# A change to a kernel

A Trainium2 kernel in Tile. Each change is traced through the code before it is run; then its result is given, and at the end why.

## The reference

~~~python
import numpy as np
import jax
import jax.numpy as jnp
def _softmax(x, axis=-1):
    return jax.nn.softmax(x, axis=axis)
def _gelu(x):
    return jax.nn.gelu(x, approximate=True)
def _silu(x):
    return jax.nn.silu(x)
def _sigmoid(x):
    return jax.nn.sigmoid(x)
def _layernorm(x, axis=-1, eps=1e-5):
    m = jnp.mean(x, axis=axis, keepdims=True)
    v = jnp.var(x, axis=axis, keepdims=True)
    return (x - m) / jnp.sqrt(v + eps)
def _scatter_add(tgt, idx, src, axis=0):
    return tgt.at[idx].add(src)
def _segment_sum(src, seg, n):
    return jax.ops.segment_sum(src, seg, n)
kernel_name = 'mk_rec_standalone_d1_rec_eca47e'
def setup_inputs(seed: int = 0):
    np.random.seed(seed)
    _w = jnp.asarray
    def _rec_inputs():
        import jax
        import jax.numpy as jnp
        _rk = jax.random.key(seed)
        r_x = -0.000520686 + 1.00062 * jax.random.normal(jax.random.fold_in(_rk, 1), (4096, 32, 16), jnp.float32)
        return r_x
    r_x = _rec_inputs()
    def _L0_rec_setup():
        import jax, jax.numpy as jnp
        import numpy as np
        EPS = 1e-05
        ROWS, FIELDS, EMB = (4096, 32, 16)
        def _batchnorm(h, gamma, beta):
            mean = jnp.mean(h, axis=(0, 2), keepdims=True)
            var = jnp.var(h, axis=(0, 2), keepdims=True)
            return (h - mean) * jax.lax.rsqrt(var + EPS) * gamma[None, :, None] + beta[None, :, None]
        def _cin_layer(out, x, W, b, gamma, beta):
            r, _, e = x.shape
            h = jnp.einsum('rne,rfe->rnfe', out, x).reshape(r, -1, e)
            h = jnp.einsum('rce,oc->roe', h, W) + b[None, :, None]
            return _batchnorm(h, gamma, beta)
        key = jax.random.key(seed)
        k = jax.random.split(key, 5)
        x = jax.random.normal(k[0], (ROWS, FIELDS, EMB), dtype=jnp.float32)
        W1 = jax.random.normal(k[1], (128, 1024), dtype=jnp.float32) * (1.0 / np.sqrt(1024))
        b1 = jax.random.normal(k[2], (128,), dtype=jnp.float32) * 0.01
        W2 = jax.random.normal(k[3], (128, 2048), dtype=jnp.float32) * (1.0 / np.sqrt(2048))
        b2 = jax.random.normal(k[4], (128,), dtype=jnp.float32) * 0.01
        g1 = jnp.ones((128,), jnp.float32)
        beta1 = jnp.zeros((128,), jnp.float32)
        g2 = jnp.ones((128,), jnp.float32)
        beta2 = jnp.zeros((128,), jnp.float32)
        return {'x': x, 'W1': W1, 'b1': b1, 'g1': g1, 'beta1': beta1, 'W2': W2, 'b2': b2, 'g2': g2, 'beta2': beta2}
    _L0_rec_all = _L0_rec_setup()
    _L0_rec_in = {k: v for k, v in _L0_rec_all.items() if k in ('W1', 'b1', 'g1', 'beta1', 'W2', 'b2', 'g2', 'beta2', )}
    del _L0_rec_all
    return {
        "r_x": r_x,
        "L0_rec_W1": _L0_rec_in["W1"],
        "L0_rec_b1": _L0_rec_in["b1"],
        "L0_rec_g1": _L0_rec_in["g1"],
        "L0_rec_beta1": _L0_rec_in["beta1"],
        "L0_rec_W2": _L0_rec_in["W2"],
        "L0_rec_b2": _L0_rec_in["b2"],
        "L0_rec_g2": _L0_rec_in["g2"],
        "L0_rec_beta2": _L0_rec_in["beta2"],
    }
def reference(r_x, L0_rec_W1, L0_rec_b1, L0_rec_g1, L0_rec_beta1, L0_rec_W2, L0_rec_b2, L0_rec_g2, L0_rec_beta2):
    import jax
    import jax.numpy as jnp
    def _L0_rec_ref(x, W1, b1, g1, beta1, W2, b2, g2, beta2):
        import jax, jax.numpy as jnp
        import numpy as np
        EPS = 1e-05
        ROWS, FIELDS, EMB = (4096, 32, 16)
        def _batchnorm(h, gamma, beta):
            mean = jnp.mean(h, axis=(0, 2), keepdims=True)
            var = jnp.var(h, axis=(0, 2), keepdims=True)
            return (h - mean) * jax.lax.rsqrt(var + EPS) * gamma[None, :, None] + beta[None, :, None]
        def _cin_layer(out, x, W, b, gamma, beta):
            r, _, e = x.shape
            h = jnp.einsum('rne,rfe->rnfe', out, x).reshape(r, -1, e)
            h = jnp.einsum('rce,oc->roe', h, W) + b[None, :, None]
            return _batchnorm(h, gamma, beta)
        h1 = _cin_layer(x, x, W1, b1, g1, beta1)
        out, direct1 = (h1[:, :64], h1[:, 64:])
        direct2 = _cin_layer(out, x, W2, b2, g2, beta2)
        agg = jnp.concatenate([direct1, direct2], axis=1)
        return agg.sum(axis=-1)
    y = _L0_rec_ref(r_x, L0_rec_W1, L0_rec_b1, L0_rec_g1, L0_rec_beta1, L0_rec_W2, L0_rec_b2, L0_rec_g2, L0_rec_beta2)
    return y
~~~

## The kernel

This version passes the check below.

~~~python
from contextlib import ExitStack, nullcontext
import concourse.bass as bass
import concourse.tile as tile
from concourse import mybir
from concourse._compat import with_exitstack
FP = mybir.dt.float32
AF = mybir.ActivationFunctionType
ALU = mybir.AluOpType
AX = mybir.AxisListType
P = 128
ROWS, FIELDS, EMB = 4096, 32, 16
SITES = ROWS * EMB
HALF = SITES // 2
T = 512
NC = HALF // T
NT = 2 * NC
RT = T // EMB
KEEP = 64
EPS = 1e-5
WRAP = 48
GROUP = 8
SG = 20
LAST = 4
STAGES = (3, 0, 1, 2)
DIFF = 16
BEGIN = 4
FIRST = 2
ENDING = 4
@with_exitstack
def tile_cin(ctx: ExitStack, tc: tile.TileContext, xa, xb, xr, xd_in, w1, w1_left, w2, bn, out):
    nc = tc.nc
    const = ctx.enter_context(tc.tile_pool(name="const", bufs=1))
    dram = ctx.enter_context(tc.tile_pool(name="dram", bufs=1, space=bass.MemoryType.DRAM))
    sums = ctx.enter_context(tc.tile_pool(name="sums", bufs=1))
    spool = ctx.enter_context(tc.tile_pool(name="spool", bufs=2))
    epool = ctx.enter_context(tc.tile_pool(name="epool", bufs=2))
    bpool = ctx.enter_context(tc.tile_pool(name="bpool", bufs=2))
    apool = ctx.enter_context(tc.tile_pool(name="apool", bufs=6))
    psum = ctx.enter_context(tc.tile_pool(name="psum", bufs=6, space=bass.MemoryType.PSUM))
    factors = ctx.enter_context(tc.tile_pool(name="factors", bufs=2, space=bass.MemoryType.PSUM))
    low, high = slice(0, KEEP), slice(KEEP, P)
    def load_bn():
        bn_sb = const.tile([P, 6], FP, tag="bn", name="bn_sb")
        nc.scalar.dma_start(bn_sb, bn)
        return bn_sb
    eps = const.tile([P, 1], FP, tag="eps", name="eps")
    nc.vector.memset(eps, EPS)
    class Stats:
        def __init__(self, name, tiles, more):
            self.name = name
            full, rest = divmod(tiles - LAST, SG)
            self.sizes = [SG] * full + [rest] * (rest > 0) + [LAST]
            n = len(self.sizes)
            self.groups = const.tile([P, n + more, 3], FP, tag=f"groups{name}", name=f"groups{name}")
            self.more = self.groups[:, n:]
            for g, size in enumerate(self.sizes):
                nc.vector.memset(self.groups[:, g, 0:1], float(size * T))
            self.group = self.at = 0
        def add(self, h):
            if self.at == 0:
                self.stats = spool.tile([P, SG, 6], FP, tag=f"stats{self.name}", name=f"stats{self.name}")
            nc.vector.bn_stats(self.stats[:, self.at, :], h)
            self.at += 1
            if self.at == self.sizes[self.group]:
                group = self.groups[:, self.group]
                nc.vector.bn_aggr(group[:, 1:3], self.stats[:, : self.at].rearrange("p a b -> p (a b)"))
                nc.vector.tensor_scalar(group[:, 2:3], group[:, 2:3], float(self.at * T), None, ALU.mult)
                self.at = 0
                self.group += 1
    class ScaleShift:
        def __init__(self, ss, rows, groups, gamma, beta, factor=1.0):
            self.groups = groups.rearrange("p a b -> p (a b)")[rows]
            self.gamma, self.beta, self.factor, self.ss = gamma[rows], beta[rows], factor, ss[rows]
            mv = const.tile([P, 2], FP, tag="mv", name="mv")
            columns = (const.tile([P, 1], FP, tag=tag, name=tag) for tag in ("sd", "ve", "mean", "r", "c", "rg"))
            self.mv = mv[rows]
            self.sd, self.half_ve, self.mean, self.r, self.c, self.rg = (column[rows] for column in columns)
            self.eps = eps[rows]
        def moments(self):
            return nc.vector.bn_aggr(self.mv, self.groups)
        def root(self):
            return nc.scalar.activation(self.sd, self.mv[:, 1:2], AF.Sqrt, bias=self.eps)
        def negatives(self):
            nc.vector.tensor_scalar(self.half_ve, self.mv[:, 1:2], EPS, -0.5, ALU.add, ALU.mult)
            return nc.vector.tensor_scalar(self.mean, self.mv[:, 0:1], -self.factor, None, ALU.mult)
        def inverse(self):
            nc.vector.reciprocal(self.r, self.sd)
            return nc.vector.tensor_scalar(self.c, self.r, self.r, self.half_ve, ALU.mult, ALU.mult)
        def scaled(self):
            return nc.scalar.activation(self.rg, self.r, AF.Identity, scale=self.gamma)
        def results(self):
            nc.vector.tensor_scalar(self.ss[:, 0:1], self.c, 1.5, self.rg, ALU.add, ALU.mult)
            return nc.vector.tensor_scalar(self.ss[:, 1:2], self.mean, self.ss[:, 0:1], self.beta, ALU.mult, ALU.add)
        def all(self):
            for step in (self.moments, self.root, self.negatives, self.inverse, self.scaled, self.results):
                step()
    def load_a(c, i):
        a = apool.tile([P, 2 * T], FP, tag="a", name="a")
        nc.sync.dma_start(a, hs[c][16 * i : 16 * (i + 1), :].unsqueeze(1).to_broadcast([16, 8, 2 * T]))
        return a
    def load_b(c):
        b = bpool.tile([P, 4, T], FP, tag="b", name="b")
        at = xb.offset + 2 * c * WRAP * T
        nc.sync.dma_start(b, bass.AP(xb.tensor, at, [[0, 16], [4 * T, 8], [1, 4 * T]]))
        return b
    def load_bx(c):
        bx = bpool.tile([P, 4, T], FP, tag="bx", name="bx")
        at = xb.offset + ((2 * c + 1) * WRAP + 2) * T
        nc.sync.dma_start(bx[:, 2:4], bass.AP(xb.tensor, at, [[0, 16], [4 * T, 8], [1, 2 * T]]))
        d = diffs[c // DIFF][c % DIFF * 8 : (c % DIFF + 1) * 8, :]
        to = bx[:, 0:2].rearrange("p q t -> p (q t)")
        nc.sync.dma_start(to, d.unsqueeze(0).to_broadcast([16, 8, 2 * T]))
        return bx
    def load_x(g, k):
        nc.sync.dma_start(xs[:, k], xd_in[2 * g + k])
    def negate(part):
        x = xs[:, 0, part * T : (part + 1) * T]
        return nc.scalar.activation(x, x, AF.Identity, scale=-1.0)
    def difference(part):
        to = slice(part * T // 2, (part + 1) * T // 2)
        return nc.vector.tensor_reduce(xd[:, to], xs[:, :, to].rearrange("p k t -> p t k"), AX.X, ALU.add)
    def store_difference(g):
        return nc.scalar.dma_start(diffs[g], xd)
    EARLY = []
    for g in range(NC // DIFF):
        at = 8 + 24 * g
        EARLY += [(at + 3 * k, lambda g=g, k=k: load_x(g, k)) for k in range(2)]
        EARLY += [(at + 12 + 2 * k, lambda k=k: negate(k)) for k in range(2)]
        EARLY += [(at + 16 + 2 * k, lambda k=k: difference(k)) for k in range(4)]
        EARLY += [(at + 23, lambda g=g: store_difference(g))]
    early = []
    EARLY += [(65, lambda: early.append(load_b(0))), (73, lambda: early.append(load_bx(0)))]
    EARLY += [(88 + 8 * k, lambda i=i: early.append(load_a(0, i))) for k, i in enumerate(STAGES)]
    loads = []
    def loaded(c):
        if c == 0:
            b, bx, *a = early
        else:
            with tc.issue_after(loads[-1].ins):
                b, bx = load_b(c), load_bx(c)
                a = [load_a(c, i) for i in STAGES]
        return dict(zip(STAGES, a)), b, bx
    lasts = {}
    def queue(engine, make):
        with tc.issue_after(lasts[engine].ins) if engine in lasts else nullcontext():
            lasts[engine] = make()
        return lasts[engine]
    ones = epool.tile([P, T], FP, tag="ed", name="ones")
    nc.vector.memset(ones, 1.0)
    begun = factors.tile([P, T], FP, tag="f", name="begun")
    for _ in range(BEGIN):
        nc.tensor.matmul(begun, ones[:, :P], ones, start=True, stop=True)
    select = bpool.tile([KEEP, 4, 16, 8], FP, tag="b", name="select")
    nc.gpsimd.memset(select, 1.0)
    nc.gpsimd.affine_select(
        out=select,
        in_=select,
        pattern=[[-16, 4], [-1, 16], [0, 8]],
        compare_op=ALU.is_equal,
        fill=0.0,
        base=0,
        channel_multiplier=1,
    )
    spread = const.tile([KEEP, P], FP, tag="spread", name="spread")
    block = const.tile([KEEP, 4], FP, tag="block", name="block")
    hs = [dram.tile([KEEP, 2 * T], FP, tag=f"h{c}", name=f"h{c}") for c in range(NC)]
    diffs = [dram.tile([P, 2 * T], FP, tag=f"x{g}", name=f"x{g}") for g in range(NC // DIFF)]
    d1 = sums.tile([P, ROWS // 2], FP, tag="sum", name="d1")
    stats1 = Stats(1, NT - ENDING, 2 * ENDING)
    ss1 = const.tile([P, 2], FP, tag="ss1", name="ss1")
    with ExitStack() as one:
        lpool = one.enter_context(tc.tile_pool(name="lpool", bufs=5))
        rpool = one.enter_context(tc.tile_pool(name="rpool", bufs=1))
        opool = one.enter_context(tc.tile_pool(name="opool", bufs=2))
        kpool = one.enter_context(tc.tile_pool(name="kpool", bufs=3))
        xpool = one.enter_context(tc.tile_pool(name="xpool", bufs=1))
        zpool = one.enter_context(tc.tile_pool(name="zpool", bufs=4))
        wpool = one.enter_context(tc.tile_pool(name="wpool", bufs=1))
        xs = bpool.tile([P, 2, 2 * T], FP, tag="bx", name="xs")
        xd = xpool.tile([P, 2 * T], FP, tag="xd", name="xd")
        def load_rem(g):
            r = rpool.tile([P, 2 * T], FP, tag="r", name="r")
            with tc.issue_after(loads[-1].ins) if loads else nullcontext():
                nc.sync.dma_start(r, bass.AP(xr.tensor, xr.offset + g * P * 2 * T, [[2 * T, P], [1, 2 * T]]))
            return r
        def load_main(t):
            a = lpool.tile([P, 2 * T], FP, tag="a", name="a")
            b = lpool.tile([P, 2 * T], FP, tag="b", name="b")
            nc.sync.dma_start(
                a, bass.AP(xa.tensor, xa.offset + t * FIELDS * 2 * T, [[2 * T, FIELDS], [0, 4], [1, 2 * T]])
            )
            at_b = bass.AP(xb.tensor, xb.offset + (t * WRAP + 2) * T, [[T, FIELDS], [4 * T, 4], [1, 2 * T]])
            loads.append((nc.sync if t > 0 else nc.scalar).dma_start(b, at_b))
            return a, b
        w1_sb = wpool.tile([P, 6, P], FP, tag="w1", name="w1_sb")
        w1_both = zpool.tile([P, 2, 4, P], FP, tag="z", name="w1_both")
        left_both = zpool.tile([P, 2, 2, P], FP, tag="z", name="left_both")
        w2_sb = const.tile([P, 16, P], FP, tag="w2", name="w2_sb")
        s_sb = const.tile([P, 4, 4, 2, KEEP], FP, tag="s", name="s_sb")
        neg_sb = const.tile([P, 2, 2, KEEP], FP, tag="neg", name="neg_sb")
        def combine_weights():
            w = w2_sb.rearrange("p (i j) o -> p i j o", j=4)
            a11, a21, a12, a22 = (w[:, :, j : j + 2, m] for j in (0, 2) for m in (low, high))
            s1, s2, s3, s4 = (s_sb[:, k] for k in range(4))
            minus = []
            for q in range(2):
                minus.append((neg_sb[:, q, 0], a21[:, STAGES[0], q], a11[:, STAGES[0], q], ALU.subtract))
                nc.vector.tensor_scalar(neg_sb[:, q, 1], a21[:, STAGES[0], q], -1.0, None, ALU.mult)
            for to, x, y, op in (
                (s1, a21, a22, ALU.add),
                (s2, s1, a11, ALU.subtract),
                (s3, a11, a21, ALU.subtract),
                (s4, a12, s2, ALU.subtract),
                *minus,
            ):
                nc.vector.tensor_tensor(to, x, y, op)
        pss = {}
        eds = {}
        evictions = []
        kept = {}
        def finish(t):
            c, half = divmod(t, 2)
            ps = pss.pop(t)
            to = slice(half * KEEP, (half + 1) * KEEP)
            if half == 0:
                eds[c] = epool.tile([P, T], FP, tag="ed", name="ed")
                kept[c] = kpool.tile([KEEP, 2 * T], FP, tag="h", name="kept")
            ed = eds[c]
            e = opool.tile([P, T], FP, tag="e", name="e")
            nc.scalar.activation(e, ps, AF.Identity, bias=b1)
            stats1.add(e)
            h = kept[c]
            nc.scalar.activation(h[:, half * T : (half + 1) * T], ps[:KEEP, :], AF.Identity, bias=b1[:KEEP])
            if half == 1:
                nc.scalar.dma_start(hs[c], kept.pop(c))
            done = nc.scalar.activation(ed[to, :], ps[KEEP:, :], AF.Identity, bias=b1[KEEP:])
            if half == 1:
                sum_direct(c)
            return done
        def sum_direct(c):
            return nc.vector.tensor_reduce(
                d1[:, c * RT : (c + 1) * RT],
                eds.pop(c).rearrange("p (r e) -> p r e", e=EMB),
                AX.X,
                ALU.add,
            )
        def multiply_leftovers(zr, r):
            return nc.vector.tensor_tensor(zr, r[:, :T], r[:, T:], ALU.mult)
        def leftovers(r):
            zr = rpool.tile([P, T], FP, tag="zr", name="zr")
            multiply_leftovers(zr, r)
            return zr
        def bank(t):
            pool, tag = (psum, "ps") if t % GROUP < 6 else (factors, "f")
            return pool.tile([P, T], FP, tag=tag, name="ps")
        def ends_with_leftovers(t):
            return t % GROUP >= 4 or t < FIRST
        def add_leftovers(t, zr):
            for k in range(4):
                rows = slice(32 * k, 32 * (k + 1))
                last = ends_with_leftovers(t + k)
                w = w1_sb[rows, 4 + (t + 4) % GROUP // 4, :]
                nc.tensor.matmul(pss[t + k], w, zr[rows, :], start=not last, stop=last)
        def multiply_main(z, a, b, k):
            n = k.stop - k.start
            return nc.vector.tensor_tensor(
                z[:, k],
                a.rearrange("p (a t) -> p a t", a=2)[:, k].unsqueeze(2).to_broadcast([P, n, 2, T]),
                b.rearrange("p (b t) -> p b t", b=2).unsqueeze(1).to_broadcast([P, n, 2, T]),
                ALU.mult,
            )
        def multiply_chunk(z, a, b, k, j):
            to = slice(k * T, (k + 1) * T), slice(j * T, (j + 1) * T)
            return nc.vector.tensor_tensor(z[:, k, j], a[:, to[0]], b[:, to[1]], ALU.mult)
        ending = NT - ENDING
        main = [load_main(0)]
        nc.sync.dma_start(w1_both, w1)
        bn_sb = load_bn()
        b1, g1, beta1, b2, g2, beta2 = (bn_sb[:, k : k + 1] for k in range(6))
        nc.scalar.activation(const.tile([P, 1], FP, tag="sd", name="table"), eps, AF.Sqrt)
        main += [load_main(t) for t in range(1, FIRST)]
        nc.sync.dma_start(left_both, w1_left)
        for k in (slice(1, 2), slice(2, 4)):
            nc.gpsimd.tensor_tensor(w1_sb[:, k], w1_both[:, 0, k], w1_both[:, 1, k], ALU.add)
        nc.gpsimd.tensor_tensor(w1_sb[:, 4:], left_both[:, 0], left_both[:, 1], ALU.add)
        r = load_rem(0)
        for t in range(NT - ENDING):
            s = t % GROUP
            if s == 1 and t > 1 or t == 3:
                r = load_rem(t // GROUP + 1)
            if FIRST <= t + 1 < NT:
                main.append(load_main(t + 1))
            if s == 0 and t > 0:
                zr = leftovers(r)
            z = zpool.tile([P, 2, 2, T], FP, tag="z", name="z")
            if t < FIRST:
                for k in range(2):
                    for j in range(2):
                        product = multiply_chunk(z, *main[0], k, j)
                        if t == k == j == 0:
                            with tc.issue_after(product.ins):
                                nc.vector.tensor_tensor(w1_sb[:, 0], w1_both[:, 0, 0], w1_both[:, 1, 0], ALU.add)
            else:
                for k in (slice(0, 1), slice(1, 2)) if t == FIRST else (slice(0, 2),):
                    product = multiply_main(z, *main[0], k)
            main.pop(0)
            if t == FIRST - 1:
                with tc.issue_after(product.ins):
                    zr = leftovers(r)
            if s % 4 == 0:
                for k in range(4):
                    pss[t + k] = bank(t + k)
            if s == 0 and t > 0:
                add_leftovers(t - 4, zr)
                add_leftovers(t, zr)
            for m in range(4):
                nc.tensor.matmul(
                    pss[t],
                    w1_sb[:, m, :],
                    z[:, m // 2, m % 2, :],
                    start=ends_with_leftovers(t) and m == 0,
                    stop=not ends_with_leftovers(t) and m == 3,
                )
            if t == FIRST - 1:
                add_leftovers(0, zr)
            if t >= ending - 2:
                evicted = finish(t - 2)
            elif t >= ending - 4:
                for done in range(2 * t - ending, 2 * t - ending + 2):
                    evicted = finish(done)
            elif t >= 4:
                evicted = finish(t - 4)
            if t == 20:
                combine_weights()
                b1_swapped = const.tile([P, 1], FP, tag="b1s", name="b1_swapped")
                for x, y in ((low, high), (high, low)):
                    nc.scalar.activation(b1_swapped[x], b1[y], AF.Identity)
            if t < 4:
                continue
            with tc.issue_after(loads[-1].ins), tc.issue_after(product.ins), tc.issue_after(evicted.ins):
                if t == 12:
                    nc.vector.tensor_reduce(spread, select.rearrange("k i n f -> k (n f) i"), AX.X, ALU.max)
                if t == 14:
                    nc.vector.tensor_reduce(block, select.rearrange("k i n f -> k i (n f)"), AX.X, ALU.max)
                if t == 6:
                    nc.sync.dma_start(w2_sb, w2)
                for at, load in EARLY:
                    if t == at:
                        load()
        half_of = (low, high)
        def matmul(ps, w, z, start, stop):
            queue("pe", lambda: nc.tensor.matmul(ps, w, z, start=start, stop=stop))
        def add_halves(banks, zs, direct, ks, begun, ended):
            for m in range(4):
                for k in ks:
                    matmul(
                        banks[k][half_of[(k + direct) % 2]],
                        w1_sb[:, m, half_of[direct]],
                        zs[k][:, m // 2, m % 2, :],
                        m == 0 and not begun,
                        m == 3 and ended,
                    )
        def add_leftovers_halves(banks, zr, direct, begun):
            for k in range(ENDING):
                rows = slice(32 * k, 32 * (k + 1))
                to = banks[k][half_of[(k + direct) % 2]]
                matmul(to, w1_sb[rows, 4, half_of[direct]], zr[rows, :], k not in begun, k in begun)
        zs = []
        for k in range(ENDING):
            if k + 1 < ENDING:
                main.append(load_main(ending + k + 1))
            zs.append(zpool.tile([P, 2, 2, T], FP, tag="z", name="z"))
            queue("dve", lambda: multiply_main(zs[k], *main.pop(0), slice(0, 2)))
            if k == 0:
                zr = rpool.tile([P, T], FP, tag="zr", name="zr")
                queue("dve", lambda: multiply_leftovers(zr, r))
        with tc.issue_after(lasts["dve"].ins):
            for t in (ending - 2, ending - 1):
                evicted = finish(t)
        banks = [psum.tile([P, T], FP, tag="ps", name="ps") for _ in range(ENDING)]
        add_leftovers_halves(banks, zr, 0, ())
        for c in range(NC - ENDING // 2, NC):
            ks = tuple(2 * c + half - ending for half in range(2))
            add_halves(banks, zs, 0, ks, True, True)
            h = kpool.tile([KEEP, 2 * T], FP, tag="h", name="kept")
            for half, k in enumerate(ks):
                at = half_of[half]
                to = h[:, half * T : (half + 1) * T]
                bias = (b1, b1_swapped)[half][at]
                with tc.issue_after(evicted.ins):
                    queue("act", lambda: nc.scalar.activation(to, banks[k][at], AF.Identity, bias=bias))
                stats = stats1.more[low, 2 * k : 2 * k + 2].rearrange("p a b -> p (a b)")
                queue("dve", lambda: nc.vector.bn_stats(stats, to))
            nc.scalar.dma_start(hs[c], h)
        kept_ss = ScaleShift(ss1, low, stats1.groups, g1, beta1)
        queue("dve", kept_ss.moments)
        queue("act", kept_ss.root)
        queue("dve", kept_ss.negatives)
        queue("dve", kept_ss.inverse)
        queue("act", kept_ss.scaled)
        queue("dve", kept_ss.results)
        blocks = const.tile([KEEP, 4, 2], FP, tag="blocks", name="blocks")
        queue(
            "dve",
            lambda: nc.vector.tensor_tensor(
                blocks,
                block.unsqueeze(2).to_broadcast([KEEP, 4, 2]),
                ss1[low, 0:2].unsqueeze(1).to_broadcast([KEEP, 4, 2]),
                ALU.mult,
            ),
        )
        keep_ps = factors.tile([P, 4, 2], FP, tag="f", name="keep_ps")
        keep = const.tile([P, 4, 2], FP, tag="keep", name="keep")
        for c in range(NC - ENDING // 2, NC):
            eds[c] = epool.tile([P, T], FP, tag="ed", name="ed")
            ks = tuple(2 * c + half - ending for half in range(2))
            if c < NC - 1:
                add_halves(banks, zs, 1, ks, False, False)
                add_leftovers_halves(banks, zr, 1, ks)
                matmul(keep_ps, spread, blocks, True, True)
                queue("dve", lambda: nc.vector.tensor_copy(keep, keep_ps))
            else:
                add_halves(banks, zs, 1, ks, True, True)
            for half, k in enumerate(ks):
                at = half_of[1 - half]
                bias = (b1, b1_swapped)[half][at]
                to = eds[c][half_of[half]]
                def evict(to=to, at=at, bias=bias, k=k):
                    return nc.scalar.activation(to, banks[k][at], AF.Identity, bias=bias)
                evictions.append(evict)
    direct = const.tile([P, 2], FP, tag="direct", name="direct")
    def direct_factors():
        for half in range(2):
            for k, factor in enumerate((1.0, float(EMB))):
                to = direct[half * KEEP : (half + 1) * KEEP, k : k + 1]
                last = nc.scalar.activation(to, ss1[high, k : k + 1], AF.Identity, scale=factor)
        return last
    def scale_direct(part):
        d = d1[:, part * T : (part + 1) * T]
        return nc.scalar.activation(d, d, AF.Identity, scale=direct[:, 0:1], bias=direct[:, 1:2])
    def write_direct():
        nc.sync.dma_start(out[0], d1)
    z2pool = ctx.enter_context(tc.tile_pool(name="z2pool", bufs=3))
    tpool = ctx.enter_context(tc.tile_pool(name="tpool", bufs=2))
    upool = ctx.enter_context(tc.tile_pool(name="upool", bufs=3))
    cpool = ctx.enter_context(tc.tile_pool(name="cpool", bufs=1))
    d2 = sums.tile([P, 2, NC, RT], FP, tag="sum2", name="d2")
    MOST = NC - 2
    groups_x = const.tile([P, 5, 3], FP, tag="groupsx", name="groups_x")
    groups2 = const.tile([P, 2, 5, 3], FP, tag="groups2", name="groups2")
    for group in (groups_x, groups2[:, 0]):
        nc.vector.memset(group[:, 0, 0:1], float(MOST * T))
    groups_of = (groups_x, groups2[:, 0])
    squares = const.tile([P, 2, MOST], FP, tag="squares", name="squares")
    totals = const.tile([P, 2, 4], FP, tag="totals", name="totals")
    first = const.tile([P, 2, 6], FP, tag="first", name="first")
    center = const.tile([P, 2, 1], FP, tag="center", name="center")
    moments = const.tile([P, 2, 4], FP, tag="moments", name="moments")
    unread = cpool.tile([P, T], mybir.dt.bfloat16, tag="unread", name="unread")
    def find_center():
        for s in range(2):
            done = nc.vector.bn_aggr(moments[:, s, 0:2], first[:, s])
        return done
    def add_square(c, s, e):
        return nc.scalar.activation(
            unread, e[:, s], AF.Square, bias=center[:, s], accum_out=squares[:, s, c : c + 1]
        )
    def sum_up(to, source, scale=1.0):
        return nc.scalar.activation(
            unread[:, : source.shape[-1]], source, AF.Identity, scale=scale, accum_out=to
        )
    def add_total(g, s):
        d = d2[:, s, 16 * g : min(16 * (g + 1), MOST)].rearrange("p c r -> p (c r)")
        return sum_up(totals[:, s, g : g + 1], d)
    def most(s):
        n = MOST * T
        mean, total, off, square = (moments[:, s, k : k + 1] for k in range(4))
        group = groups_of[s][:, 0]
        yield lambda: sum_up(total, totals[:, s], scale=1.0 / n)
        yield lambda: sum_up(square, squares[:, s])
        yield lambda: nc.scalar.activation(group[:, 1:2], total, AF.Identity)
        yield lambda: nc.scalar.activation(off, total, AF.Square, bias=center[:, s])
        yield lambda: nc.scalar.activation(group[:, 2:3], off, AF.Identity, scale=float(-n), bias=square)
    def swap_group(which):
        for x, y in ((low, high), (high, low)):
            last = nc.scalar.activation(groups2[x, 1, which], groups_x[y, which], AF.Identity)
        return last
    beta2_emb = const.tile([P, 1], FP, tag="beta2e", name="beta2_emb")
    nc.scalar.activation(beta2_emb, beta2, AF.Identity, scale=float(EMB))
    b2_swapped = const.tile([P, 1], FP, tag="b2s", name="b2_swapped")
    for x, y in ((low, high), (high, low)):
        nc.scalar.activation(b2_swapped[x], b2[y], AF.Identity)
    direct_stats = const.tile([P, ENDING // 2, 6], FP, tag="dstats", name="direct_stats")
    direct_ss = ScaleShift(ss1, high, stats1.groups, g1, beta1)
    def stats_direct(k):
        for half, rows in enumerate((low, high)):
            to = stats1.more[high, 4 * k + 2 * half : 4 * k + 2 * half + 2].rearrange("p a b -> p (a b)")
            source = direct_stats[rows, k]
            sums_left.append(lambda to=to, source=source: nc.scalar.activation(to, source, AF.Identity))
        return nc.vector.bn_stats(direct_stats[:, k], eds[NC - ENDING // 2 + k])
    def moments_direct():
        direct_ss.moments()
        sums_left.append(direct_ss.root)
        return direct_ss.negatives()
    def inverse_direct():
        sums_left.append(direct_ss.scaled)
        return direct_ss.inverse()
    idle = [lambda k=k: stats_direct(k) for k in range(ENDING // 2)]
    idle += [lambda c=c: sum_direct(c) for c in range(NC - ENDING // 2, NC)]
    idle += [moments_direct, inverse_direct, direct_ss.results]
    def dve(make):
        return queue("dve", make)
    def act(to, source, **scale_bias):
        return queue("act", lambda: nc.scalar.activation(to, source, AF.Identity, **scale_bias))
    def add(to, x, y):
        return dve(lambda: nc.vector.tensor_tensor(to, x, y, ALU.add))
    def multiply(z, a, b):
        a = a.unsqueeze(1).unsqueeze(1).to_broadcast([P, 2, 2, T])
        dve(lambda: nc.vector.tensor_tensor(z, a, b.rearrange("p (k q) t -> p k q t", k=2), ALU.mult))
    def multiply_part(z, a, b, q):
        a = a.unsqueeze(1).to_broadcast([P, 2, T])
        dve(lambda: nc.vector.tensor_tensor(z[:, :, q], a, b.rearrange("p (k q) t -> p k q t", k=2)[:, :, q], ALU.mult))
    def factor(a, i, half):
        f = factors.tile([P, T], FP, tag="f", name="f")
        act(f, a[:, half * T : (half + 1) * T], scale=keep[:, i, 0:1], bias=keep[:, i, 1:2])
        return f
    def weights(i, q):
        w = [w2_sb[:, 4 * i + j, m] for j in (q, 2 + q) for m in (low, high)]
        return w + [s_sb[:, k, i, q, :] for k in range(4)]
    class Sums:
        def __init__(self):
            banks = [psum.tile([P, T], FP, tag="ps", name=name) for name in ("x21", "x62", "x34", "x57")]
            x21, x62, x34, x57 = self.banks = banks
            self.of = {
                0: x21[low], 1: x21[high], 6: x62[low], 2: x62[high], 3: x34[low], 4: x34[high], 5: x57[low], 7: x57[high]
            }
            self.started = set()
        def matmul(self, x, w, b, stop=False):
            start = x not in self.started
            self.started.add(x)
            queue("pe", lambda: nc.tensor.matmul(self.of[x], w, b, start=start, stop=stop))
    def sum_first(z):
        t2 = tpool.tile([P, 2, T], FP, tag="t2", name="t2")
        queue("pool", lambda: nc.gpsimd.tensor_tensor(t2[:, 0], z[:, 1, 0], z[:, 0, 0], ALU.add))
        return t2
    def sum_rest(z, b11, t2, by_q, by_k):
        t14 = upool.tile([P, 2, 2, T], FP, tag="t14", name="t14")
        add(t2[:, 1], z[:, 1, 1], b11)
        twice = t2.unsqueeze(1).to_broadcast([P, 2, 2, T])
        parts = (slice(0, 1), slice(1, 2)), (slice(0, 2),)
        for k in parts[not by_k]:
            for q in parts[not by_q]:
                queue("pool", lambda: nc.gpsimd.tensor_tensor(t14[:, k, q], z[:, 2 + k.start : 2 + k.stop, q], twice[:, k, q], ALU.subtract))
        return t2, t14
    class Stage:
        def __init__(self, sums_, i, z, t, ends):
            self.sums, self.ends = sums_, ends
            self.w = [weights(i, q) for q in range(2)]
            self.b11, self.t3, self.b22, self.b21 = ([z[:, k, q] for q in range(2)] for k in range(4))
            if t is not None:
                t2, t14 = t
                self.t2, self.t1, self.t4 = ([x[:, q] for q in range(2)] for x in (t2, t14[:, 0], t14[:, 1]))
        def one(self, x, k, b, q, last=1):
            self.sums.matmul(x, self.w[q][k], b[q], self.ends and q == last)
        def ordinary(self):
            for q in range(2):
                a11, a21, a12, a22, s1, s2, s3, s4 = self.w[q]
                minus_s3, minus_a21 = (neg_sb[:, q, k] for k in range(2))
                for x, u, y, v in ((3, s4, 2, a11), (5, s1, 4, a21)):
                    self.sums.matmul(x, u, self.b22[q])
                    self.sums.matmul(y, v, self.b11[q])
                for x, u, y, v in ((3, minus_s3, 2, a12), (5, minus_a21, 4, a22)):
                    self.sums.matmul(x, u, self.t3[q])
                    self.sums.matmul(y, v, self.b21[q])
        def x2(self):
            for q, x in ((1, 0), (0, 2)):
                self.sums.matmul(x, self.w[q][2], self.b21[q], self.ends)
        def x31(self):
            for q in range(2):
                self.one(3, 7, self.b22, q)
                self.one(1, 0, self.b11, q)
        def x67(self):
            for q in range(2):
                self.one(6, 5, self.t2, q)
                self.one(7, 6, self.t3, q)
        def at_last(self, before):
            self.x2()
            for q in (1, 0):
                self.one(6, 5, self.t2, q, 0)
                self.one(1, 0, self.b11, q, 0)
            before.x54()
            for q in range(2):
                self.one(5, 4, self.t1, q)
                self.one(7, 6, self.t3, q)
            for q in range(2):
                self.one(3, 7, self.b22, q)
                self.one(4, 3, self.t4, q)
        def x54(self):
            for q in range(2):
                self.one(5, 4, self.t1, q)
                self.one(4, 3, self.t4, q)
    def combine(c, sums_):
        x21, x62, x34, x57 = sums_.banks
        both = cpool.tile([P, T], FP, tag="both", name="both")
        act(both[low], x21[high])
        act(both[high], x21[high], bias=b2_swapped[high])
        e = cpool.tile([P, 2, T], FP, tag="e", name="e")
        act(e[high, 0], x21[low])
        yield
        add(both, both, x62)
        if c == NC - 1:
            add(e[high, 0], e[high, 0], both[high])
        yield
        u2 = cpool.tile([P, T], FP, tag="u2", name="u2")
        act(u2[low], both[low], bias=b2[low])
        act(u2[high], both[low], bias=b2_swapped[low])
        yield
        u3 = cpool.tile([P, T], FP, tag="u3", name="u3")
        add(u3, u2, x57)
        yield
        act(e[low, 0], u3[high])
        if c < NC - 1:
            act(x57[high], both[high])
        yield
        if c == NC - 1:
            add(e[low, 0], e[low, 0], x57[low])
        add(e[:, 1], u3, x34)
        yield
        if 0 < c < MOST:
            queue("act", lambda: add_square(c, 1, e))
        yield
        if c < NC - 1:
            add(e[:, 0], e[:, 0], x57)
        yield
        if c == 0:
            for s in range(2):
                dve(lambda: nc.vector.bn_stats(first[:, s], e[:, s]))
            dve(find_center)
            for s in range(2):
                act(center[:, s], moments[:, s, 0:1], scale=-1.0)
                act(squares[:, s, 0:1], moments[:, s, 1:2], scale=float(T))
        elif c < MOST:
            queue("act", lambda: add_square(c, 0, e))
        else:
            at = slice(1 + 2 * (c - MOST), 3 + 2 * (c - MOST))
            for s in range(2):
                stats = groups_of[s][:, at].rearrange("p a b -> p (a b)")
                dve(lambda: nc.vector.bn_stats(stats, e[:, s]))
                if s == 0:
                    queue("act", lambda: swap_group(at))
        yield
        dve(
            lambda: nc.vector.tensor_reduce(
                d2[:, :, c, :], e.rearrange("p s (r e) -> p s r e", e=EMB), AX.X, ALU.add
            )
        )
        if c % 16 == 15 or c == MOST - 1:
            sums_left.extend(lambda s=s: add_total(c // 16, s) for s in range(2))
        if c == MOST - 1:
            for s in range(2):
                sums_left.extend(most(s))
            sums_left.append(lambda: swap_group(slice(0, 1)))
        yield
    sums_left = evictions[2:]
    steps, steps_before = iter(()), iter(())
    waiting = None
    following = loaded(0)
    f1, f2 = (factor(following[0][STAGES[0]], STAGES[0], half) for half in range(2))
    for evict in evictions[:2]:
        queue("act", evict)
    for c in range(NC):
        raw, b, bx = following
        sums_ = Sums()
        for k, i in enumerate(STAGES):
            z = z2pool.tile([P, 4, 2, T], FP, tag="zz", name="zz")
            t = None
            if c == k == 0:
                for q in range(2):
                    multiply_part(z[:, 0::3], f1, b, q)
                    multiply_part(z[:, 1:3], f2, bx, q)
            else:
                multiply(z[:, 0::3], f1, b)
                if k == 1:
                    next(steps, None)
                f2 = factor(raw[i], i, 1)
                b11 = factors.tile([P, T], FP, tag="f", name="b11")
                act(b11, z[:, 0, 1])
                if k == 1:
                    next(steps, None)
                multiply(z[:, 1:3], f2, bx)
                t2 = sum_first(z)
            next(steps_before if k == 0 else steps, None)
            if k == 3 and idle:
                dve(idle.pop(0))
            if c > 0 or k > 0:
                t = sum_rest(z, b11, t2, (c, k) <= (1, 0), (c, k) == (NC - 1, 3))
            if k < 3:
                f1 = factor(raw[STAGES[k + 1]], STAGES[k + 1], 0)
            elif c + 1 < NC:
                following = loaded(c + 1)
                f1 = factor(following[0][STAGES[0]], STAGES[0], 0)
            next(steps, None)
            for _ in range(min(len(sums_left), 4 if c == NC - 1 else 1)):
                queue("act", sums_left.pop(0))
            stage = Stage(sums_, i, z, t, k == 3)
            if c == k == 0:
                stage.ordinary()
            elif (c, k) == (NC - 1, 3):
                stage.at_last(waiting)
            else:
                stage.x2()
                products = [stage.x31]
                if waiting:
                    products.insert(k > 0, waiting.x54)
                for issue in products:
                    issue()
                stage.x67()
            if c > 0 or k > 0:
                waiting = stage
            if c == 9 and k == 2:
                queue("act", direct_factors)
            if 10 <= c < 14 and k == 2:
                queue("act", lambda: scale_direct(c - 10))
            if c == 15 and k == 2:
                with tc.issue_after(loads[-1].ins):
                    write_direct()
        steps, steps_before = combine(c, sums_), steps
    assert not sums_left and not idle
    next(steps_before)
    for _ in range(9):
        next(steps)
    ss2 = const.tile([P, 2], FP, tag="ss2", name="ss2")
    ScaleShift(ss2, slice(0, P), groups2.rearrange("p s g k -> p (s g) k"), g2, beta2_emb, float(EMB)).all()
    swapped = const.tile([P, 2], FP, tag="swapped", name="swapped")
    dx, dy = (d2[:, s].rearrange("p c r -> p (c r)") for s in range(2))
    part = ROWS // 8
    def scale(d, piece, ss):
        dve(lambda: nc.vector.tensor_scalar(d[:, piece], d[:, piece], ss[:, 0:1], ss[:, 1:2], ALU.mult, ALU.add))
    first, middle, end = slice(0, part), slice(part, 3 * part), slice(3 * part, 4 * part)
    begin, rest = slice(0, 2 * part), slice(2 * part, 4 * part)
    scale(dy, first, ss2)
    nc.sync.dma_start(out[2][:, first], dy[:, first])
    act(swapped[low], ss2[high])
    act(swapped[high], ss2[low])
    act(dx[:, begin], dx[:, begin], scale=swapped[:, 0:1], bias=swapped[:, 1:2])
    nc.scalar.dma_start(out[1][:, begin], dx[:, begin])
    scale(dy, middle, ss2)
    nc.sync.dma_start(out[2][:, middle], dy[:, middle])
    with tc.issue_after(lasts["dve"].ins):
        next(steps)
    scale(dy, end, ss2)
    nc.sync.dma_start(out[2][:, end], dy[:, end])
    scale(dx, rest, swapped)
    nc.scalar.dma_start(out[1][:, rest], dx[:, rest])
def kernel(**inputs):
    import numpy as np
    import concourse.bacc as bacc
    from concourse.bass_utils import run_bass_kernel_spmd
    x = np.asarray(inputs["r_x"])
    w1 = np.asarray(inputs["L0_rec_W1"])
    w2 = np.asarray(inputs["L0_rec_W2"])
    xt = x.transpose(1, 0, 2).reshape(FIELDS, 2, NC, T).transpose(2, 1, 0, 3).reshape(NT, FIELDS, T)
    n = np.arange(FIELDS)
    xa = np.stack([xt, xt[:, (n + 2) % FIELDS]], axis=2)
    xb = xt[:, np.arange(WRAP) % FIELDS]
    xr = np.stack([xt[:, :16], xt[:, 16:]], axis=2)
    xr = np.concatenate([xr[:4], xr, xr[-4:]]).reshape(NT // GROUP + 1, GROUP // 4, 4, 16, 2, T)
    xr = xr.transpose(0, 2, 1, 3, 4, 5).reshape(NT // GROUP + 1, P, 2, T)
    xd = xt[1::2].reshape(NC // DIFF, DIFF, 8, 2, 2, T).transpose(0, 3, 1, 2, 4, 5).reshape(-1, P, 2 * T)
    w1nf = w1.reshape(P, FIELDS, FIELDS)
    w1t = np.zeros((P, 6, P), w1.dtype)
    w1m = np.zeros((P, 6, P), w1.dtype)
    for a in range(2):
        for b in range(2):
            for g in range(4):
                i, j = (n + 2 * a) % FIELDS, (n + 4 * g + 2 + b) % FIELDS
                w1t[4 * n + g, 2 * a + b] = w1nf[:, i, j].T
                if (i != j).all():
                    w1m[4 * n + g, 2 * a + b] = w1nf[:, j, i].T
    lo = np.arange(16)
    for q in range(4):
        for u in range(2):
            w1t[32 * q + 16 * u + lo, 4 + u] = w1nf[:, lo, lo + 16].T
            w1m[32 * q + 16 * u + lo, 4 + u] = w1nf[:, lo + 16, lo].T
    w1_both = np.stack([w1t, w1m], axis=1)
    w2t = np.ascontiguousarray(w2.reshape(P, 4, 16, 8, 4).transpose(2, 3, 1, 4, 0)).reshape(P, 16, P)
    bn = np.stack(
        [np.asarray(inputs[f"L0_rec_{k}"]) for k in ("b1", "g1", "beta1", "b2", "g2", "beta2")], axis=1
    )
    nc = bacc.Bacc("TRN2", target_bir_lowering=False, num_devices=1)
    arrays, args = {}, []
    for name, a in (("xa", xa), ("xb", xb), ("xr", xr), ("xd", xd), ("w1", w1_both[:, :, :4]), ("left", w1_both[:, :, 4:]), ("w2", w2t), ("bn", bn)):
        a = np.ascontiguousarray(a)
        arrays[f"in_{name}"] = a
        args.append(
            nc.dram_tensor(f"in_{name}", a.shape, mybir.dt.from_np(a.dtype), kind="ExternalInput").ap()
        )
    out = nc.dram_tensor("out", (3, P, ROWS // 2), FP, kind="ExternalOutput").ap()
    with tile.TileContext(nc) as tc:
        tile_cin(tc, *args, out)
    r = run_bass_kernel_spmd(nc, [arrays], core_ids=[0])
    d, x, y = r.results[0]["out"].reshape(3, 2, KEEP, ROWS // 2)
    rows = [np.concatenate(blocks) for blocks in ((d[0], x[1], y[1]), (d[1], y[0], x[0]))]
    return np.ascontiguousarray(np.concatenate(rows, axis=1).T)
~~~

## The check

Each version is built for the chip and then run in the instruction-level simulator with its race detector on. The run must end, and the outputs must be finite and agree with the reference within bounds. A version can fail by a data race, a semaphore race, a deadlock, NaN or inf, wrong values, a read of memory that it has not written, or a refusal by the build. The simulator fills memory that was never written with NaN and refuses most reads of bytes that still belong to an earlier tile. Tile gives a tile its slot at its first write; tiles of one tag take their slots in the order in which the code first writes them, while other ready work may be reordered; a deadlock over slots is found when the kernel is built.

## Change 1, to the kernel above

~~~diff
--- before.py
+++ after.py
@@ -123,14 +123,14 @@
         return nc.scalar.dma_start(diffs[g], xd)
     EARLY = []
     for g in range(NC // DIFF):
-        at = 8 + 24 * g
+        at = 14 + 24 * g
         EARLY += [(at + 3 * k, lambda g=g, k=k: load_x(g, k)) for k in range(2)]
         EARLY += [(at + 12 + 2 * k, lambda k=k: negate(k)) for k in range(2)]
         EARLY += [(at + 16 + 2 * k, lambda k=k: difference(k)) for k in range(4)]
         EARLY += [(at + 23, lambda g=g: store_difference(g))]
     early = []
-    EARLY += [(65, lambda: early.append(load_b(0))), (73, lambda: early.append(load_bx(0)))]
-    EARLY += [(88 + 8 * k, lambda i=i: early.append(load_a(0, i))) for k, i in enumerate(STAGES)]
+    EARLY += [(52, lambda: early.append(load_b(0))), (72, lambda: early.append(load_bx(0)))]
+    EARLY += [(at, lambda i=i: early.append(load_a(0, i))) for at, i in zip((94, 99, 104, 114), STAGES)]
     loads = []
     def loaded(c):
         if c == 0:
@@ -286,8 +286,8 @@
         r = load_rem(0)
         for t in range(NT - ENDING):
             s = t % GROUP
-            if s == 1 and t > 1 or t == 3:
-                r = load_rem(t // GROUP + 1)
+            if s == 4 or t == ending - 1:
+                r = load_rem((t + 5) // GROUP)
             if FIRST <= t + 1 < NT:
                 main.append(load_main(t + 1))
             if s == 0 and t > 0:
@@ -330,7 +330,7 @@
                     evicted = finish(done)
             elif t >= 4:
                 evicted = finish(t - 4)
-            if t == 20:
+            if t == 34:
                 combine_weights()
                 b1_swapped = const.tile([P, 1], FP, tag="b1s", name="b1_swapped")
                 for x, y in ((low, high), (high, low)):
@@ -342,7 +342,7 @@
                     nc.vector.tensor_reduce(spread, select.rearrange("k i n f -> k (n f) i"), AX.X, ALU.max)
                 if t == 14:
                     nc.vector.tensor_reduce(block, select.rearrange("k i n f -> k i (n f)"), AX.X, ALU.max)
-                if t == 6:
+                if t == 26:
                     nc.sync.dma_start(w2_sb, w2)
                 for at, load in EARLY:
                     if t == at:
~~~

### Trace

**1. The hunks, in order.**
- Hunk 1a: `at = 14 + 24 * g` moves the `load_x`, `negate`, `difference` and `store_difference` calls six trips later. It touches `xs` (bpool, tag "bx"), `xd`, and `diffs[g]` in DRAM.
- Hunk 1b: `load_b(0)` moves from 65 to 52, `load_bx(0)` from 73 to 72, and the four `load_a(0, i)` from 88, 96, 104, 112 to 94, 99, 104, 114. Tags "b", "bx" and "a"; list `early`.
- Hunk 2: the condition and index of `load_rem` change. It touches `r` (rpool, bufs=1).
- Hunk 3: `combine_weights()` and `b1_swapped` move from t = 20 to t = 34. They read `w2_sb` and write `s_sb`, `neg_sb` and `b1_swapped`.
- Hunk 4: the load of `w2_sb` moves from t = 6 to t = 26.

**2. Constants.** SITES = 65536, HALF = 32768, NC = 64, NT = 128, `ending` = 124. The main loop runs t = 0..123. NC // DIFF = 4, so g = 0..3.

**3. Does every EARLY entry still fall in the loop?** For g = 0, at = 14: loads at 14 and 17, negations at 26 and 28, differences at 30, 32, 34, 36, store at 37. For g = 1, at = 38: loads 38 and 41, negations 50 and 52, differences 54 to 60, store 61. For g = 3, at = 86: loads 86 and 89, negations 98 and 100, differences 102 to 108, store 109. All are at least 4, so `if t < 4: continue` skips none, and all are below 124. The tuples hold evaluated integers, and the lambdas bind g and k as defaults, so no late binding of `at` matters.

**4. Is `xs` overwritten too early?** The last read for g = 0 is `difference(3)` at 36, and the next writer is `load_x(1, 0)` at 38. Program order is read, then write, on the same tile, so the tracked WAR dependency holds the DMA. Inside a group, `negate(0)` at 26 follows `load_x(g, 0)` at 14, and `difference(0)` and `difference(1)` read columns 0..511, which `negate(0)` has covered. `difference(2)` and `difference(3)` at 34 and 36 read columns 512..1023, negated at 28. For `xd`, `store_difference(0)` reads at 37 and `difference(0)` of g = 1 writes at 54, again in that order.

**5. Tag "bx", bufs=2.** The first tile written is `xs`, at t = 14. The second is the `bx` of `load_bx(0)`, at t = 72. Two slots serve two tiles while `xs` lives until 108. The third tile comes from `loaded(1)`, after the main loop, when the last reader of `xs` is already in program order before it. Nothing waits on a later instruction.

**6. Does `load_bx(0)` at 72 read written DRAM?** It reads `diffs[0][0:8, :]`, since c // DIFF = 0 and c % DIFF = 0. `diffs[0]` is stored at t = 37, formerly 31. Write precedes read by 35 trips, and the DMA-to-DMA order comes from the dependency on the DRAM tile, not from queue placement. Later c = 16, 32, 48 read `diffs[1..3]`, stored at 61, 85 and 109, all before phase two.

**7. Tag "b" in bpool.** `select` is written first, before the loop, and is read at t = 12 and 14. `load_b(0)` at 52 takes the second slot. Its source is the input `xb`, so moving it earlier exposes no unwritten data.

**8. Order of `early`.** `b, bx, *a = early` wants b first, then bx, then `a` in STAGES order. The trips give 52, 72, then 94 (i = 3), 99 (i = 0), 104 (i = 1), 114 (i = 2). `dict(zip(STAGES, a))` therefore pairs them correctly. `hs[0]` is written by `finish(1)` at t = 5, before 94. apool has six slots for these four tiles. At t = 104, `difference(1)` of g = 3 and `load_a` coincide, but they share no buffer.

**9. `load_rem`: which group is in `r` when it is read?** The host code prepends `xr[:4]`, so group g covers t = 8g-4 .. 8g+3. `r` holds group 0 at the start, read at t = 1 by `leftovers(r)`.
- t = 4: s = 4, index (4+5)//8 = 1. It is read at t = 8, for tiles 4..11. Correct.
- t = 12: index 17//8 = 2, read at t = 16.
- Middle, t = 60: index 65//8 = 8, read at t = 64, tiles 60..67. Correct.
- t = 116: index 121//8 = 15, read at t = 120, tiles 116..123.
- t = 123 = `ending - 1`: s = 3, index 128//8 = 16, covering 124..127. It is read by `multiply_leftovers(zr, r)` in the ending.

The DRAM array has NT // GROUP + 1 = 17 groups, so index 16 is in bounds. No trip meets both conditions. The former t = 3 load is gone, and t = 4 stands in for it before the read at 8.

**10. Can the single slot of `r` deadlock?** The load at t = 4 needs the release of group 0, read at t = 1. The load at t = 12 needs the read at t = 8. The load at t = 123 needs the read at t = 120. At each load the releasing reader is earlier in program order. `issue_after(loads[-1].ins)` at t = 123 refers to the `b` load of tile 123, already traced at t = 122, because `load_main(t + 1)` follows `load_rem` in the trip. The `a`/`b` slots of lpool (5) are freed by earlier multiplies, and those never need this `r`. The ending's `zr` waits for matmuls issued at t = 120, which need only group 15. No cycle appears.

**11. Is `w2_sb` loaded before `combine_weights`?** The load is at t = 26 and the reads are at t = 34, so program order is write then read, and the tracked RAW dependency covers it. Reversal would have been the failure here, but 26 < 34 closes it. Other readers of `w2_sb`, through `weights`, are in phase two. Outside `combine_weights` itself, `s_sb` and `neg_sb` are first read by `Stage` there as well. `b1_swapped` is first used in the ending, after t = 123, and is written whole: `low` from `b1[high]`, `high` from `b1[low]`.

**12. Do the new neighbours form a cycle?** At t = 34 the vector queue gets the combine instructions and then `difference(2)`, which lies under `issue_after(product.ins)`, an edge to an earlier instruction. At t = 26, `negate(0)` on ScalarE and the `w2_sb` DMA on sync carry edges to `evicted` and `loads[-1]`, both already traced. All added edges point backward. Neither group touches PSUM, and no shape, operand or pool size changed, so legality and space stand as they were.

**13. Weighing.** Every moved write still precedes its first read, and every moved tile request finds its slot's last reader already traced. The riskiest new access is `multiply_leftovers(zr, r)` in the ending, which depends on `t == ending - 1` giving `load_rem(16)`; the line `r = load_rem((t + 5) // GROUP)` with t = 123 closes it. The next riskiest is `combine_weights` on `w2_sb`, closed by `if t == 26`. The forecast is that the version passes.

Verdict before the run: it passes the check (chance of passing: 95 in 100).

### Result

The version passed the check. It also gave the right result on a Trainium2 chip.

## Why change 1 passed

A near version gave wrong values:

~~~text
output 0 (4096, 192): relative error 4.301e-02 (under 2e-2 is asked for); farthest at (2036, 23): 4.124513149261475 for -0.37600159645080566
~~~

From that version to this one:

~~~diff
--- before.py
+++ after.py
@@ -288,5 +288,5 @@
             s = t % GROUP
             if s == 4 or t == ending - 1:
-                r = load_rem((t + 4) // GROUP)
+                r = load_rem((t + 5) // GROUP)
             if FIRST <= t + 1 < NT:
                 main.append(load_main(t + 1))
~~~

The fragile place is the one-slot `r` and the group it holds when read. By the host code, group g covers tiles 8g-4 to 8g+3, so tiles 124 to 127 need group 16. The loads at t = 4, 12, ..., 116 fetch groups 1 to 15. None of those trips can supply group 16, because the next s = 4 would be t = 124, outside the loop. The branch `t == ending - 1` supplies it at t = 123, and `(t + 5) // GROUP` gives 128 // 8 = 16.

The near version differs only in `(t + 4) // GROUP`. At s = 4 both forms agree: 8 // 8 and 9 // 8 are 1, 120 // 8 and 121 // 8 are 15. At t = 123 it gives 127 // 8 = 15, so the last four tiles take the leftover products of tiles 116 to 119. All values are finite and every dependency is tracked, so only the comparison can catch it. The message fits: row 2036 starts at site 32576, in chunk 63 of the first half, which is tile 126, and column 23 is a first-layer direct output. The rule comes from the code's own layout.

The `w2_sb` load at t = 26 still precedes its first reader at t = 34.

The trace in hindsight. The forecast was right. Step 9 decided it: it ran `load_rem` at 4, 12, 60, 116 and 123, obtained 128 // 8 = 16 for the last, and tied that group to tiles 124..127. Step 13 named the same load as the riskiest access, and the near version fails exactly there. Step 10 rightly found each earlier reader of the single slot already traced, and the build bears this out. Step 11 settled the `w2_sb` order. The result settles the doubt about slot deadlock in steps 5 and 10.

To carry over. When a change moves a grouped load and rewrites its index, evaluate the index at the regular trips and separately at the extra trip for the tail, and compare each with the group layout made by the host.
